# Finer-grained hand-off of embedding pairs and block diagonals between VectorE, ScalarE and TensorE, plus a reordered first MLP layer on the last tile

A Trainium2 kernel in raw Bass, reviewed for correctness before it was run.

## The reference

~~~python
import numpy as np
import jax
import jax.numpy as jnp
def _softmax(x, axis=-1):
    return jax.nn.softmax(x, axis=axis)
def _gelu(x):
    return jax.nn.gelu(x, approximate=True)
def _silu(x):
    return jax.nn.silu(x)
def _sigmoid(x):
    return jax.nn.sigmoid(x)
def _layernorm(x, axis=-1, eps=1e-05):
    m = jnp.mean(x, axis=axis, keepdims=True)
    v = jnp.var(x, axis=axis, keepdims=True)
    return (x - m) / jnp.sqrt(v + eps)
def _scatter_add(tgt, idx, src, axis=0):
    return tgt.at[idx].add(src)
def _segment_sum(src, seg, n):
    return jax.ops.segment_sum(src, seg, n)
kernel_name = 'mk_dlrm_tower_d1_rec_r8_75a49c'
def setup_inputs(seed: int=0):
    np.random.seed(seed)
    _w = jnp.asarray
    def _rec_inputs():
        import jax
        import jax.numpy as jnp
        _tk = jax.random.key(seed)
        dense_ctx = jax.random.normal(jax.random.fold_in(_tk, 190), (1024, 16), jnp.float32)
        ids = jnp.stack([jax.random.randint(jax.random.fold_in(_tk, 200 + f), (1024,), 0, v, jnp.int32) for f, v in enumerate([12500, 1250, 1250, 125000, 1000, 125000, 125000, 1000, 12500, 1000, 1000, 125000, 12500, 12500, 1000, 125000, 125000, 1000, 1000, 1250, 125000, 1000, 12500, 1000, 12500, 1000])], axis=1)
        tbl_0 = 0.05 * jax.random.normal(jax.random.fold_in(_tk, 500 + 0), (12500, 32), jnp.float32)
        tbl_1 = 0.05 * jax.random.normal(jax.random.fold_in(_tk, 500 + 1), (1250, 32), jnp.float32)
        tbl_2 = 0.05 * jax.random.normal(jax.random.fold_in(_tk, 500 + 2), (1250, 32), jnp.float32)
        tbl_3 = 0.05 * jax.random.normal(jax.random.fold_in(_tk, 500 + 3), (125000, 32), jnp.float32)
        tbl_4 = 0.05 * jax.random.normal(jax.random.fold_in(_tk, 500 + 4), (1000, 32), jnp.float32)
        tbl_5 = 0.05 * jax.random.normal(jax.random.fold_in(_tk, 500 + 5), (125000, 32), jnp.float32)
        tbl_6 = 0.05 * jax.random.normal(jax.random.fold_in(_tk, 500 + 6), (125000, 32), jnp.float32)
        tbl_7 = 0.05 * jax.random.normal(jax.random.fold_in(_tk, 500 + 7), (1000, 32), jnp.float32)
        tbl_8 = 0.05 * jax.random.normal(jax.random.fold_in(_tk, 500 + 8), (12500, 32), jnp.float32)
        tbl_9 = 0.05 * jax.random.normal(jax.random.fold_in(_tk, 500 + 9), (1000, 32), jnp.float32)
        tbl_10 = 0.05 * jax.random.normal(jax.random.fold_in(_tk, 500 + 10), (1000, 32), jnp.float32)
        tbl_11 = 0.05 * jax.random.normal(jax.random.fold_in(_tk, 500 + 11), (125000, 32), jnp.float32)
        tbl_12 = 0.05 * jax.random.normal(jax.random.fold_in(_tk, 500 + 12), (12500, 32), jnp.float32)
        tbl_13 = 0.05 * jax.random.normal(jax.random.fold_in(_tk, 500 + 13), (12500, 32), jnp.float32)
        tbl_14 = 0.05 * jax.random.normal(jax.random.fold_in(_tk, 500 + 14), (1000, 32), jnp.float32)
        tbl_15 = 0.05 * jax.random.normal(jax.random.fold_in(_tk, 500 + 15), (125000, 32), jnp.float32)
        tbl_16 = 0.05 * jax.random.normal(jax.random.fold_in(_tk, 500 + 16), (125000, 32), jnp.float32)
        tbl_17 = 0.05 * jax.random.normal(jax.random.fold_in(_tk, 500 + 17), (1000, 32), jnp.float32)
        tbl_18 = 0.05 * jax.random.normal(jax.random.fold_in(_tk, 500 + 18), (1000, 32), jnp.float32)
        tbl_19 = 0.05 * jax.random.normal(jax.random.fold_in(_tk, 500 + 19), (1250, 32), jnp.float32)
        tbl_20 = 0.05 * jax.random.normal(jax.random.fold_in(_tk, 500 + 20), (125000, 32), jnp.float32)
        tbl_21 = 0.05 * jax.random.normal(jax.random.fold_in(_tk, 500 + 21), (1000, 32), jnp.float32)
        tbl_22 = 0.05 * jax.random.normal(jax.random.fold_in(_tk, 500 + 22), (12500, 32), jnp.float32)
        tbl_23 = 0.05 * jax.random.normal(jax.random.fold_in(_tk, 500 + 23), (1000, 32), jnp.float32)
        tbl_24 = 0.05 * jax.random.normal(jax.random.fold_in(_tk, 500 + 24), (12500, 32), jnp.float32)
        tbl_25 = 0.05 * jax.random.normal(jax.random.fold_in(_tk, 500 + 25), (1000, 32), jnp.float32)
        _rk = jax.random.fold_in(_tk, 7)
        W_top1 = 0.0606339 * jax.random.normal(jax.random.fold_in(_tk, 801), (272, 512), jnp.float32)
        W_top2 = 0.0441942 * jax.random.normal(jax.random.fold_in(_tk, 802), (512, 256), jnp.float32)
        W_top3 = 0.0625 * jax.random.normal(jax.random.fold_in(_tk, 803), (256, 1), jnp.float32)
        b_top1 = jnp.zeros((512,), jnp.float32)
        b_top2 = jnp.zeros((256,), jnp.float32)
        return (dense_ctx, ids, tbl_0, tbl_1, tbl_2, tbl_3, tbl_4, tbl_5, tbl_6, tbl_7, tbl_8, tbl_9, tbl_10, tbl_11, tbl_12, tbl_13, tbl_14, tbl_15, tbl_16, tbl_17, tbl_18, tbl_19, tbl_20, tbl_21, tbl_22, tbl_23, tbl_24, tbl_25, W_top1, b_top1, W_top2, b_top2, W_top3)
    dense_ctx, ids, tbl_0, tbl_1, tbl_2, tbl_3, tbl_4, tbl_5, tbl_6, tbl_7, tbl_8, tbl_9, tbl_10, tbl_11, tbl_12, tbl_13, tbl_14, tbl_15, tbl_16, tbl_17, tbl_18, tbl_19, tbl_20, tbl_21, tbl_22, tbl_23, tbl_24, tbl_25, W_top1, b_top1, W_top2, b_top2, W_top3 = _rec_inputs()
    def _L0_rec_setup():
        import jax, jax.numpy as jnp
        import numpy as np
        M_FIELDS = 26
        H1 = 128
        H2 = 128
        BATCH = 256
        EMB_K = 32
        def _cin_layer(x_prev, x0, W, b):
            return jnp.einsum('bik,bjk,hij->bhk', x_prev, x0, W) + b[None, :, None]
        key = jax.random.key(seed)
        k0, k1, k2, k3, k4 = jax.random.split(key, 5)
        inputs = jax.random.normal(k0, (BATCH, M_FIELDS, EMB_K), dtype=jnp.float32)
        W1 = jax.random.normal(k1, (H1, M_FIELDS, M_FIELDS), dtype=jnp.float32) * 0.05
        b1 = jax.random.normal(k2, (H1,), dtype=jnp.float32) * 0.05
        W2 = jax.random.normal(k3, (H2, H1, M_FIELDS), dtype=jnp.float32) * 0.05
        b2 = jax.random.normal(k4, (H2,), dtype=jnp.float32) * 0.05
        return {'inputs': inputs, 'W1': W1, 'b1': b1, 'W2': W2, 'b2': b2}
    _L0_rec_all = _L0_rec_setup()
    _L0_rec_in = {k: v for k, v in _L0_rec_all.items() if k in ('W1', 'b1', 'W2', 'b2')}
    del _L0_rec_all
    return {'dense_ctx': dense_ctx, 'ids': ids, 'tbl_0': tbl_0, 'tbl_1': tbl_1, 'tbl_2': tbl_2, 'tbl_3': tbl_3, 'tbl_4': tbl_4, 'tbl_5': tbl_5, 'tbl_6': tbl_6, 'tbl_7': tbl_7, 'tbl_8': tbl_8, 'tbl_9': tbl_9, 'tbl_10': tbl_10, 'tbl_11': tbl_11, 'tbl_12': tbl_12, 'tbl_13': tbl_13, 'tbl_14': tbl_14, 'tbl_15': tbl_15, 'tbl_16': tbl_16, 'tbl_17': tbl_17, 'tbl_18': tbl_18, 'tbl_19': tbl_19, 'tbl_20': tbl_20, 'tbl_21': tbl_21, 'tbl_22': tbl_22, 'tbl_23': tbl_23, 'tbl_24': tbl_24, 'tbl_25': tbl_25, 'W_top1': W_top1, 'b_top1': b_top1, 'W_top2': W_top2, 'b_top2': b_top2, 'W_top3': W_top3, 'L0_rec_W1': _L0_rec_in['W1'], 'L0_rec_b1': _L0_rec_in['b1'], 'L0_rec_W2': _L0_rec_in['W2'], 'L0_rec_b2': _L0_rec_in['b2']}
def reference(dense_ctx, ids, tbl_0, tbl_1, tbl_2, tbl_3, tbl_4, tbl_5, tbl_6, tbl_7, tbl_8, tbl_9, tbl_10, tbl_11, tbl_12, tbl_13, tbl_14, tbl_15, tbl_16, tbl_17, tbl_18, tbl_19, tbl_20, tbl_21, tbl_22, tbl_23, tbl_24, tbl_25, W_top1, b_top1, W_top2, b_top2, W_top3, L0_rec_W1, L0_rec_b1, L0_rec_W2, L0_rec_b2):
    import jax
    import jax.numpy as jnp
    def _L0_rec_ref(inputs, W1, b1, W2, b2):
        import jax, jax.numpy as jnp
        import numpy as np
        M_FIELDS = 26
        H1 = 128
        H2 = 128
        BATCH = 256
        EMB_K = 32
        def _cin_layer(x_prev, x0, W, b):
            return jnp.einsum('bik,bjk,hij->bhk', x_prev, x0, W) + b[None, :, None]
        x1 = _cin_layer(inputs, inputs, W1, b1)
        x2 = _cin_layer(x1, inputs, W2, b2)
        res = jnp.concatenate([x1, x2], axis=1)
        return jnp.sum(res, axis=-1)
    e = jnp.stack([tbl_0[ids[:, 0]], tbl_1[ids[:, 1]], tbl_2[ids[:, 2]], tbl_3[ids[:, 3]], tbl_4[ids[:, 4]], tbl_5[ids[:, 5]], tbl_6[ids[:, 6]], tbl_7[ids[:, 7]], tbl_8[ids[:, 8]], tbl_9[ids[:, 9]], tbl_10[ids[:, 10]], tbl_11[ids[:, 11]], tbl_12[ids[:, 12]], tbl_13[ids[:, 13]], tbl_14[ids[:, 14]], tbl_15[ids[:, 15]], tbl_16[ids[:, 16]], tbl_17[ids[:, 17]], tbl_18[ids[:, 18]], tbl_19[ids[:, 19]], tbl_20[ids[:, 20]], tbl_21[ids[:, 21]], tbl_22[ids[:, 22]], tbl_23[ids[:, 23]], tbl_24[ids[:, 24]], tbl_25[ids[:, 25]]], axis=1)
    z = _L0_rec_ref(e, L0_rec_W1, L0_rec_b1, L0_rec_W2, L0_rec_b2)
    z = z.reshape(z.shape[0], -1)
    h = jnp.concatenate([z, dense_ctx], axis=1)
    h = jnp.maximum(h @ W_top1 + b_top1, 0.0)
    h = jnp.maximum(h @ W_top2 + b_top2, 0.0)
    y = h @ W_top3
    return y
_drawn_inputs = setup_inputs
def setup_inputs(seed=0):
    import zlib
    import numpy as np
    out = dict(_drawn_inputs(seed))
    spreads = {'b_top1': (0.0, 2.0), 'b_top2': (0.0, 0.8)}
    factors = {'tbl_0': 8.0,
     'tbl_1': 8.0,
     'tbl_2': 8.0,
     'tbl_3': 8.0,
     'tbl_4': 8.0,
     'tbl_5': 8.0,
     'tbl_6': 8.0,
     'tbl_7': 8.0,
     'tbl_8': 8.0,
     'tbl_9': 8.0,
     'tbl_10': 8.0,
     'tbl_11': 8.0,
     'tbl_12': 8.0,
     'tbl_13': 8.0,
     'tbl_14': 8.0,
     'tbl_15': 8.0,
     'tbl_16': 8.0,
     'tbl_17': 8.0,
     'tbl_18': 8.0,
     'tbl_19': 8.0,
     'tbl_20': 8.0,
     'tbl_21': 7.715,
     'tbl_22': 8.0,
     'tbl_23': 8.0,
     'tbl_24': 8.0,
     'tbl_25': 8.0,
     'L0_rec_W1': 8.0,
     'L0_rec_W2': 4.173,
     'dense_ctx': 5.916}
    for name, (base, spread) in spreads.items():
        noise = np.random.default_rng([zlib.crc32(name.encode()), seed]).standard_normal(out[name].shape)
        drawn = base * np.exp(spread * noise) if base else spread * noise
        out[name] = jnp.asarray(drawn.astype(out[name].dtype))
    for name, factor in factors.items():
        out[name] = (out[name] * factor).astype(out[name].dtype)
    return out
~~~

## The kernel before

This version passed the check below.

~~~python
from contextlib import ExitStack
import concourse.bass as bass
from concourse import mybir
F32 = mybir.dt.float32
I32 = mybir.dt.int32
ALU = mybir.AluOpType
ACT = mybir.ActivationFunctionType
def build_tower(nc, dense, ids, tables, w_top1, b_top1, w_top2, b_top2, w_top3, w1, b1, w2, b2, out, gram_rows):
    B, DC = dense.shape
    NF = len(tables)
    K = tables[0].shape[1]
    H = w1.shape[0]
    N1, N2 = w_top1.shape[1], w_top2.shape[1]
    P = 128
    Q = P // K
    NA, NU, NT = 13, 8, 5
    NB = NU + NT
    U0, T0 = NA, NA + NU
    def n_pairs(n):
        return n * (n + 1) // 2
    PA, PB, PT = n_pairs(NA), n_pairs(NB), n_pairs(NT)
    ONE_ROW = PA
    T_ROW = PA + 1
    CUBIC_ROWS = T_ROW + PT
    ROWS = (PB, CUBIC_ROWS + NA)
    L0, L1 = 1 + NA + NU, NF
    COLS = L0 + L1
    WRAP_A, WRAP_T = NA // 2, NT // 2
    SLOT_B = NA + WRAP_A
    SLOT_T = SLOT_B + NB + NU
    SLOTS = SLOT_B + 2 * NB + WRAP_T
    SLOT_L = WRAP_A
    l_order = [(WRAP_A + i) % NA for i in range(NA)] + list(range(NA, NF))
    C_BB = 0
    C_AA = C_BB + PB
    C_B1 = C_AA + PA
    C_TT = C_B1 + 1
    C_AB = C_TT + PT
    C_UU = C_AB + NA * NB
    C_TU = C_UU + NU * NU
    RW = C_TU + NT * NU
    UB = 16
    UNITS = 4
    BT = P // Q
    TILES = B // P
    QUAD = 4
    GRAMS = NA * NF
    NG = -(-GRAMS // P)
    GC = -(-GRAMS // NG)
    VR = max(PB, CUBIC_ROWS)
    C1, C2 = N1 // P, N2 // P
    FILLS_T = BT // QUAD * 2
    VOFF = [(0, l_order[i]) for i in range(NA + NU)] + [(1, f) for f in l_order]
    NV = len(VOFF)
    assert K == 32 and NF == NA + NB and NA % 2 and NB % 2 and NT % 2 and H == P
    assert RW <= 512 and COLS == NV + 1 and NG == 3 and NA == NB and C_AA + VR <= RW
    with ExitStack() as ctx:
        def sb(name, shape, dt=F32):
            return ctx.enter_context(nc.sbuf_tensor(name, shape, dt))
        def sem(name):
            return ctx.enter_context(nc.semaphore(name))
        early = sb("early", [P, NF * NF + 2 * NF * H + RW + GRAMS + TILES * DC + C1 * B])
        moments = early[:, 0:COLS * P]
        cubic_w = sb("cubic_w", [VR, NV, H])
        pairs = sb("pairs", [P, UNITS, UB, sum(ROWS)])
        block_e = sb("block_e", [P, UNITS, UB, Q, 1 + NF])
        rows_e = sb("rows_e", [P, 2, NF * K])
        emb_t = sb("emb_t", [P, SLOTS, BT])
        late = sb("late", [P, NB * RW])
        gram_w = sb("gram_w", [GC, NG + 1, H])
        wt1 = sb("wt1", [P, 3, N1])
        wt2 = sb("wt2", [P, C1, N2])
        wt3 = sb("wt3", [P, C2])
        dense_y = sb("dense_y", [P, B])
        dense_t = dense_y[0:DC, :]
        y_all = dense_y[32:33, :]
        ids_all = sb("ids_all", [P, TILES, NF], I32)
        ids_now = sb("ids_now", [P, 2, NF], I32)
        ident = sb("ident", [P, P])
        bias1 = sb("bias1", [P, C1])
        bias2 = sb("bias2", [P, C2])
        bias_in = sb("bias_in", [P, 2])
        bias_z = sb("bias_z", [P, 2])
        ring = [ctx.enter_context(nc.psum_tensor(f"ring{i}", [P, 512], F32)) for i in range(4)]
        z_bank = [ctx.enter_context(nc.psum_tensor(f"z_bank{i}", [P, 512], F32)) for i in range(2)]
        h2_bank = [ctx.enter_context(nc.psum_tensor(f"h2_bank{i}", [P, 512], F32)) for i in range(2)]
        class Region:
            def __init__(self, base):
                self.base, self.at = base, 0
            def take(self, n):
                self.at += n
                return self.base[:, self.at - n:self.at]
            def take3(self, c, n):
                return self.take(c * n).rearrange("p (c n) -> p c n", n=n)
        pre = Region(early)
        w1_raw = pre.take(NF * NF)
        w2_raw = pre.take(H * NF)
        w2_t = pre.take(NF * H)
        w1_sym = pre.take(RW)
        gram_w_rows = pre.take(GRAMS)
        dense_rows = pre.take3(TILES, DC)
        dense_h = pre.take3(C1, B)
        assert COLS * P <= NF * NF + 2 * NF * H
        cin_a = pairs[:, 2:4].rearrange("p u b r -> p (u b r)")[:, 0:NA * RW]
        cin_b = late[:, 0:NB * RW]
        layers = Region(late)
        gram = layers.take3(NG, P)
        z_sb = layers.take3(2, P)
        h1_sum = layers.take3(C1, P)
        h1_sb = layers.take3(C1, P)
        h2_sb = layers.take3(C2, P)
        def cin(f):
            return (cin_a, f * RW) if f < NA else (cin_b, (f - NA) * RW)
        def needed(f):
            return (C_BB, C_UU) if f < NA else (C_BB, C_TU) if f < T0 else (C_AA, RW)
        pairs_flat = [pairs[:, u].rearrange("p b r -> p (b r)") for u in range(UNITS)]
        block_flat = [block_e[:, u].rearrange("p b q f -> p (b q f)") for u in range(UNITS)]
        RS = sum(ROWS)
        QS = 1 + NF
        emb = emb_t[:].rearrange("p s b -> p (s b)")
        def view(base, off, *dims):
            return bass.AP(base.tensor, base.offset + off, [list(base.ap[0])] + [list(d) for d in dims])
        ids_in = sem("ids_in")
        w1_in, w2_in, b_in, dense_in = sem("w1_in"), sem("w2_in"), sem("b_in"), sem("dense_in")
        mlp_w_in, wt1_dense_in = sem("mlp_w_in"), sem("wt1_dense_in")
        gathered = [[sem(f"gathered_{part}{slot}") for part in "ab"] for slot in range(2)]
        gram_out, gram_in = sem("gram_out"), sem("gram_in")
        y_out = sem("y_out")
        ident0, ident_ready, ids_copied = sem("ident0"), sem("ident_ready"), sem("ids_copied")
        ids_passed = sem("ids_passed")
        slot_free = sem("slot_free")
        emb_ready = sem("emb_ready")
        unit_ready = sem("unit_ready")
        w1_sym_ready, gram_rows_ready = sem("w1_sym_ready"), sem("gram_rows_ready")
        h1_summed = sem("h1_summed")
        sym_step, cin_w_ready, bias_ready = sem("sym_step"), sem("cin_w_ready"), sem("bias_ready")
        begun = sem("begun")
        ring_full = sem("ring_full")
        z_full, h2_full, y_full = sem("z_full"), sem("h2_full"), sem("y_full")
        ring_drained = sem("ring_drained")
        diagonal_ready = sem("diagonal_ready")
        z_ready, h2_ready, y_ready = sem("z_ready"), sem("h2_ready"), sem("y_ready")
        n_w2t = -(-NF // 4)
        n_dense = B // 512
        assert n_dense == 2
        n_v = -(-NV // 4)
        first_dense = 0
        first_w2t = first_dense + n_dense + C1
        first_gw = first_w2t + n_w2t + C1
        first_cin = first_gw + 1
        first_main = first_cin + NF
        first_v = first_main + FILLS_T
        FILLS_U = FILLS_T // 2
        FILLS_K = FILLS_T + C1
        assert first_main % 4 == 0 and FILLS_U % 4 == 0 and FILLS_K % 4 == 0 and n_v % 4 == 0
        CONSTS0 = UNITS + UNITS * Q + 2
        CONSTS = CONSTS0 + 2
        WARM_UP = 9
        MADE_0, MADE_1 = 6, 8 + Q
        def start(k):
            if isinstance(k, int) and k == 0:
                return first_main
            return k * FILLS_K + (first_v + n_v - FILLS_K)
        def end(k):
            return first_v + n_v if isinstance(k, int) and k == 0 else start(k) + FILLS_K
        def layer1_fill(k):
            return end(k) if isinstance(k, int) and k == TILES - 1 else start(k + 1) + FILLS_U
        def batch_rows(k):
            return slice(k * P, (k + 1) * P) if isinstance(k, int) else bass.ds(k * P, P)
        N_SYM = sum(1 + 2 * (n // 2) for n in (NA, NB, NT)) + 4
        N_FIRST = sum(1 + 2 * (n // 2) for n in (NA, NB)) + NT + NB - 1
        N_SECOND = sum(2 * (n // 2) for n in (NA, NB)) + NT - 1
        def diagonal(u, h, q):
            part = slice(q * K, (q + 1) * K)
            return (view(block_flat[u][part], q * QS + 1, [Q * QS, UB], [1, NF]),
                    view(emb[part], SLOT_L * BT + h * UB, [1, UB], [BT, NF]))
        def rotations(n, d):
            return [(0, n, 0)] if d == 0 else [(0, n - d, 0), (n - d, d, n)]
        block = ctx.enter_context(nc.Block())
        @block.sync
        def _(sp):
            sp.dma_start(ids_all[:], ids.rearrange("(t p) f -> p t f", p=P)).then_inc(ids_in, 16)
            sp.dma_start(wt1[0:DC, 2, :], w_top1[2 * P:2 * P + DC, :]).then_inc(wt1_dense_in, 16)
            sp.dma_start(w2_raw, w2.rearrange("h i l -> h (i l)")).then_inc(w2_in, 16)
            sp.dma_start(w1_raw, w1.rearrange("h i j -> h (i j)")).then_inc(w1_in, 16)
            sp.dma_start(bias_in[:, 0:1], b1.rearrange("(h a) -> h a", a=1)).then_inc(b_in, 16)
            sp.dma_start(bias_in[:, 1:2], b2.rearrange("(h a) -> h a", a=1)).then_inc(b_in, 16)
            sp.dma_start(wt1[:, 0:2, :], w_top1[0:2 * P, :].rearrange("(c p) n -> p c n", p=P)).then_inc(mlp_w_in, 16)
            sp.dma_start(wt2[:], w_top2.rearrange("(c p) n -> p c n", p=P)).then_inc(mlp_w_in, 16)
            with nc.allow_non_contiguous_dma(reason="small vectors onto the partitions"):
                sp.dma_start(wt3[:], w_top3.rearrange("(c p) a -> p (c a)", p=P)).then_inc(mlp_w_in, 16)
                sp.dma_start(bias1[:], b_top1.rearrange("(c p) -> p c", p=P)).then_inc(mlp_w_in, 16)
                sp.dma_start(bias2[:], b_top2.rearrange("(c p) -> p c", p=P)).then_inc(mlp_w_in, 16)
            def stack_gram(k):
                sp.wait_ge(ring_drained, end(k))
                src = view(moments[CUBIC_ROWS:ROWS[1]], L0 * P, [P, NF], [1, P])
                sp.dma_start(gram_rows, src).then_inc(gram_out, 16)
                sp.wait_ge(gram_out, k * 16 + 16)
                rows = gram_rows.rearrange("i l b -> (i l) b")
                for c in range(NG):
                    n = min(GC, GRAMS - c * GC)
                    sp.dma_start(gram[0:n, c, :], rows[c * GC:c * GC + n, :]).then_inc(gram_in, 16)
            stack_gram(0)
            with sp.Fori(1, TILES) as k:
                stack_gram(k)
            sp.wait_ge(y_ready, TILES)
            sp.dma_start(out.rearrange("b a -> a b"), y_all).then_inc(y_out, 16)
            sp.wait_ge(y_out, 16)
        @block.gpsimd
        def _(pool):
            nc.gpsimd.memset(ident[:], 0.0).then_inc(ident0, 1)
            pool.wait_ge(ident0, 1)
            nc.gpsimd.affine_select(out=ident[:], in_=ident[:], pattern=[[-1, P]], compare_op=ALU.not_equal,
                                    fill=1.0, base=0, channel_multiplier=1).then_inc(ident_ready, 1)
            pool.sem_inc(slot_free, 2)
            pool.wait_ge(ids_in, 16)
            with pool.Fori(0, TILES // 2) as pair:
                for slot in range(2):
                    pool.wait_ge(slot_free, pair * 2 + slot + 1)
                    nc.gpsimd.tensor_copy(ids_now[:, slot, :], ids_all[:, bass.ds(pair * 2 + slot, 1), :]).then_inc(ids_copied, 1)
                    pool.wait_ge(ids_copied, pair * 2 + slot + 1)
                    pool.sem_inc(ids_passed, 1)
                    for f in range(NF):
                        nc.gpsimd.indirect_dma_start(
                            out=rows_e[:, slot, f * K:(f + 1) * K], out_offset=None, in_=tables[f],
                            in_offset=bass.IndirectOffsetOnAxis(ap=ids_now[:, slot, f:f + 1], axis=0),
                        ).then_inc(gathered[slot][0 if f < NA else 1], 16)
        @block.vector
        def _(dve):
            def add(dst, a, b, signal):
                nc.vector.tensor_tensor(dst, a, b, ALU.add).then_inc(signal, 1)
            def copy(dst, src, signal):
                nc.vector.tensor_copy(dst, src).then_inc(signal, 1)
            def ones_row(u):
                nc.vector.memset(pairs[:, u, :, PB + ONE_ROW:PB + ONE_ROW + 1], 1.0).then_inc(unit_ready, 1)
            for u in range(UNITS):
                nc.vector.memset(block_e[:, u], 0.0).then_inc(unit_ready, 1)
            dve.wait_ge(unit_ready, UNITS)
            for u in range(UNITS):
                for q in range(Q):
                    nc.vector.memset(block_e[q * K:(q + 1) * K, u, :, q, 0:1], 1.0).then_inc(unit_ready, 1)
            for u in range(2):
                ones_row(u)
            dve.wait_ge(w1_in, 16)
            dve.wait_ge(b_in, 32)
            for at, n, f0 in ((C_BB, NB, U0), (C_AA, NA, 0), (C_TT, NT, T0)):
                copy(view(w1_sym, at, [1, n]), view(w1_raw, f0 * (NF + 1), [NF + 1, n]), w1_sym_ready)
                for d in range(1, n // 2 + 1):
                    for i, m, wrap in rotations(n, d):
                        a, b = f0 + i, f0 + i + d - wrap
                        add(view(w1_sym, at + d * n + i, [1, m]), view(w1_raw, a * NF + b, [NF + 1, m]),
                            view(w1_raw, b * NF + a, [NF + 1, m]), w1_sym_ready)
            copy(view(w1_sym, C_B1, [1, 1]), bias_in[:, 0:1], w1_sym_ready)
            add(view(w1_sym, C_AB, [NB, NA], [1, NB]), view(w1_raw, U0, [NF, NA], [1, NB]),
                view(w1_raw, U0 * NF, [1, NA], [NF, NB]), w1_sym_ready)
            add(view(w1_sym, C_TU, [NU, NT], [1, NU]), view(w1_raw, T0 * NF + U0, [NF, NT], [1, NU]),
                view(w1_raw, U0 * NF + T0, [1, NT], [NF, NU]), w1_sym_ready)
            copy(view(w1_sym, C_UU, [NU, NU], [1, NU]), view(w1_raw, U0 * NF + U0, [NF, NU], [1, NU]), w1_sym_ready)
            first = NA - WRAP_A
            copy(view(gram_w_rows, 0, [NF, NA], [1, first]), view(w1_raw, WRAP_A, [NF, NA], [1, first]), gram_rows_ready)
            copy(view(gram_w_rows, first, [NF, NA], [1, WRAP_A]), view(w1_raw, 0, [NF, NA], [1, WRAP_A]), gram_rows_ready)
            add(view(gram_w_rows, NA, [NF, NA], [1, NB]), view(w1_raw, U0, [NF, NA], [1, NB]),
                view(w1_raw, U0 * NF, [1, NA], [NF, NB]), gram_rows_ready)
            nc.vector.tensor_scalar(bias_z[:], bias_in[:], float(K), None, ALU.mult).then_inc(bias_ready, 1)
            def fold(dst, src, signal):
                add(dst, dst, src, signal)
            def cin_view(f, column, *dims):
                part, at = cin(f)
                return view(part, at + column, *dims)
            def first_pass(sig):
                for n, at, own0, l0, nl, ls, xs in ((NA, C_AA, 0, U0, NB, 1, NB), (NB, C_BB, U0, 0, NA, NB, 1)):
                    for d in range(n // 2 + 1):
                        for i, m, wrap in rotations(n, d):
                            j = i + d - wrap
                            fold(cin_view(l0, at + d * n + i, [RW, nl], [1, m]),
                                 cin_view(own0 + j, C_AB + i * xs, [ls, nl], [RW + xs, m]), sig)
                for d in range(NT):
                    fold(tu_cell(d), cin_view(T0 + d, C_TU, [1, NU], [RW + NU, NT - d]), sig)
                for e in range(1, NB):
                    u_lo, u_hi = max(0, NU - e), min(NU - 1, NB - 1 - e)
                    at = e * NB + u_lo if e <= NB // 2 else (NB - e) * NB + e + u_lo
                    m = u_hi - u_lo + 1
                    fold(cin_view(U0, C_BB + at, [RW, NU], [1, m]),
                         cin_view(U0 + e + u_lo, C_UU + u_lo, [NU, NU], [RW + 1, m]), sig)
            def tu_cell(d):
                at = d * NB + NU if d <= NB // 2 else (NB - d) * NB + NU + d
                return cin_view(U0, C_BB + at, [RW, NU], [1, NT - d])
            def second_pass(sig):
                for n, at, own0, l0, nl, ls, xs in ((NA, C_AA, 0, U0, NB, 1, NB), (NB, C_BB, U0, 0, NA, NB, 1)):
                    for d in range(1, n // 2 + 1):
                        for i, m, wrap in rotations(n, d):
                            j = i + d - wrap
                            fold(cin_view(l0, at + d * n + i, [RW, nl], [1, m]),
                                 cin_view(own0 + i, C_AB + j * xs, [ls, nl], [RW + xs, m]), sig)
                for d in range(1, NT):
                    fold(tu_cell(d), cin_view(T0, C_TU + d * NU, [1, NU], [RW + NU, NT - d]), sig)
            def transpose_rows(slot, dst, f, n, signal):
                nc.vector.transpose(view(emb, dst * BT, [1, n * BT]),
                                    rows_e[:, slot, f * K:(f + n) * K]).then_inc(signal, 1)
            def make_pairs(u, h, at, n, s):
                b0 = h * UB
                nc.vector.tensor_tensor(
                    view(pairs_flat[u], at, [RS, UB], [n, n // 2 + 1], [1, n]),
                    view(emb, s * BT + b0, [1, UB], [0, n // 2 + 1], [BT, n]),
                    view(emb, s * BT + b0, [1, UB], [BT, n // 2 + 1], [BT, n]),
                    ALU.mult).then_inc(unit_ready, 1)
            def make_a(slot, gathers, made, tiles, free):
                dve.wait_ge(gathered[slot][0], gathers * NA)
                dve.wait_ge(unit_ready, made)
                transpose_rows(slot, 0, 0, NA, emb_ready)
                transpose_rows(slot, NA, 0, WRAP_A, emb_ready)
                dve.wait_ge(emb_ready, tiles * 4 + 2)
                for h in range(2):
                    u = slot * 2 + h
                    if free is not None:
                        dve.wait_ge(begun, free + h)
                    make_pairs(u, h, PB, NA, 0)
                    copy(view(pairs_flat[u], PB + CUBIC_ROWS, [RS, UB], [1, NA]),
                         view(emb, h * UB, [1, UB], [BT, NA]), unit_ready)
            def make_b(slot, gathers, tiles):
                dve.wait_ge(gathered[slot][1], gathers * NB)
                transpose_rows(slot, SLOT_B, U0, NB, emb_ready)
                transpose_rows(slot, SLOT_B + NB, U0, NB, emb_ready)
                transpose_rows(slot, SLOT_B + 2 * NB, T0, WRAP_T, slot_free)
                dve.wait_ge(emb_ready, tiles * 4 + 4)
                dve.wait_ge(slot_free, tiles + 3)
                for h in range(2):
                    u = slot * 2 + h
                    if h == 1:
                        for q in range(Q):
                            copy(*diagonal(u, h, q), unit_ready)
                    make_pairs(u, h, 0, NB, SLOT_B)
                    make_pairs(u, h, PB + T_ROW, NT, SLOT_T)
            def add_dense(k):
                for m in range(C1):
                    dve.wait_ge(ring_full, layer1_fill(k) + (m + 1))
                    nc.vector.tensor_tensor(h1_sum[:, m, :], ring[m][:, 0:P], dense_h[:, m, batch_rows(k)],
                                            ALU.add).then_inc(h1_summed, 1)
            make_a(0, 16, CONSTS0, 0, None)
            make_b(0, 16, 0)
            dve.wait_ge(ring_drained, first_cin + NF)
            first_pass(sym_step)
            dve.wait_ge(sym_step, N_FIRST)
            second_pass(cin_w_ready)
            dve.wait_ge(ring_drained, first_v + n_v)
            for u in range(2, UNITS):
                ones_row(u)
            make_a(1, 16, CONSTS + MADE_1, 1, None)
            make_b(1, 16, 1)
            add_dense(0)
            with dve.Fori(1, TILES // 2) as pair:
                for slot in range(2):
                    k = pair * 2 + slot
                    make_a(slot, pair * 16 + 16, pair * (2 * MADE_1) + (CONSTS + slot * MADE_1),
                           k, pair * 6 + (3 * slot - 4))
                    make_b(slot, pair * 16 + 16, k)
                    add_dense(k - 1)
            add_dense(TILES - 1)
        @block.tensor
        def _(pe):
            fill = [0]
            def ring_bank():
                n = fill[0]
                fill[0] += 1
                if n >= 4:
                    pe.wait_ge(ring_drained, n - 3)
                return ring[n % 4]
            pe.wait_ge(ident_ready, 1)
            for _ in range(WARM_UP):
                nc.tensor.matmul(ring[3][:, 0:P], ident[:], ident[:], start=True, stop=True)
            pe.wait_ge(dense_in, 16)
            for c in range(n_dense):
                bank = ring_bank()
                for t in range(4):
                    mm = nc.tensor.transpose(bank[0:DC, t * P:(t + 1) * P], dense_rows[:, c * 4 + t, :], ident[:])
                mm.then_inc(ring_full, 1)
            def layer1_dense(c):
                pe.wait_ge(wt1_dense_in, 16)
                pe.wait_ge(ring_drained, first_dense + c + 1)
                for m in range(C1):
                    bank = ring_bank()
                    nc.tensor.matmul(bank[:, :], wt1[0:DC, 2, m * P:(m + 1) * P], dense_t[:, c * 512:(c + 1) * 512],
                                     start=True, stop=True).then_inc(ring_full, 1)
            layer1_dense(0)
            pe.wait_ge(w2_in, 16)
            w2v = w2_raw.rearrange("h (i l) -> h i l", l=NF)
            for c in range(n_w2t):
                bank = ring_bank()
                for f in range(4 * c, min(4 * c + 4, NF)):
                    mm = nc.tensor.transpose(bank[:, (f % 4) * H:(f % 4 + 1) * H], w2v[:, :, f], ident[:])
                mm.then_inc(ring_full, 1)
            layer1_dense(1)
            pe.wait_ge(gram_rows_ready, 3)
            pe.wait_ge(w1_sym_ready, N_SYM)
            bank = ring_bank()
            for c in range(NG):
                n = min(GC, GRAMS - c * GC)
                nc.tensor.transpose(bank[0:n, c * H:(c + 1) * H], gram_w_rows[:, c * GC:c * GC + n], ident[:])
            nc.tensor.transpose(bank[0:PB, NG * H:(NG + 1) * H], w1_sym[:, C_BB:C_BB + PB], ident[:]).then_inc(ring_full, 1)
            pe.wait_ge(ring_drained, first_w2t + n_w2t)
            for f in range(NF):
                bank = ring_bank()
                c0, c1 = needed(f)
                nc.tensor.matmul(bank[:, 0:c1 - c0], w2_t[:, f * H:(f + 1) * H], w1_sym[:, c0:c1],
                                 start=True, stop=True).then_inc(ring_full, 1)
            def transpose_cubic():
                pe.wait_ge(cin_w_ready, N_SECOND)
                for c in range(n_v):
                    n = first_v + c
                    bank = ring[n % 4]
                    pe.wait_ge(ring_drained, n - 3)
                    for v in range(4 * c, min(4 * c + 4, NV)):
                        g, f = VOFF[v]
                        part, at = cin(f)
                        at += C_BB if g == 0 else C_AA
                        mm = nc.tensor.transpose(bank[0:VR, (v % 4) * H:(v % 4 + 1) * H], part[:, at:at + VR], ident[:])
                    mm.then_inc(ring_full, 1)
            def unit_moments(at, off, made, u):
                pe.wait_ge(unit_ready, made)
                for n in range(off, off + FILLS_U):
                    quad, g = (n - off) // 2, n % 2
                    bank = ring[n % 4]
                    pe.wait_ge(ring_drained, at + (n - 3))
                    cols = L0 if g == 0 else L1
                    for b in range(quad * QUAD, (quad + 1) * QUAD):
                        to = b % QUAD * Q * cols
                        mm = nc.tensor.matmul(bank[0:ROWS[g], to:to + Q * cols],
                                              pairs[:, u, b, 0:PB] if g == 0 else pairs[:, u, b, PB:RS],
                                              view(block_flat[u], b * Q * QS + g, [QS, Q], [1, cols]),
                                              start=True, stop=True)
                        if n == off and b == 0:
                            mm.then_inc(begun, 1)
                    mm.then_inc(ring_full, 1)
            def sums(k):
                first = isinstance(k, int) and k == 0
                if not first:
                    pe.wait_ge(ring_drained, end(k))
                for v in range(NV):
                    if first and v % 4 == 0:
                        pe.wait_ge(ring_drained, first_v + v // 4 + 1)
                    g, f = VOFF[v]
                    rows = PB if g == 0 else (CUBIC_ROWS if f >= T0 else T_ROW)
                    mm = nc.tensor.matmul(z_bank[1][:, 0:P], cubic_w[0:rows, v, :], moments[0:rows, (v + 1) * P:(v + 2) * P],
                                          start=(v == 0), stop=(v == NV - 1))
                    if v == 0:
                        mm.then_inc(begun, 1)
                mm.then_inc(z_full, 1)
                nc.tensor.matmul(z_bank[0][:, 0:P], gram_w[0:PB, NG, :], moments[0:PB, 0:P], start=True, stop=False)
                pe.wait_ge(gram_in, k * (16 * NG) + 16 * NG)
                for c in range(NG):
                    rows = min(GC, GRAMS - c * GC)
                    mm = nc.tensor.matmul(z_bank[0][:, 0:P], gram_w[0:rows, c, :], gram[0:rows, c, :],
                                          start=False, stop=(c == NG - 1))
                mm.then_inc(z_full, 1)
                if not (isinstance(k, int) and k == 0):
                    layer3(k - 1)
            def layer1(k):
                for m in range(C1):
                    for part in range(2):
                        if m == 0:
                            pe.wait_ge(z_ready, k * 2 + (part + 1))
                        if part == 0:
                            pe.wait_ge(ring_drained, layer1_fill(k) + (m - 3))
                        mm = nc.tensor.matmul(ring[m][:, 0:P], wt1[:, 1 - part, m * P:(m + 1) * P], z_sb[:, 1 - part, :],
                                              start=(part == 0), stop=(part == 1))
                    mm.then_inc(ring_full, 1)
            def layer2(k):
                for c in range(C1):
                    pe.wait_ge(ring_drained, layer1_fill(k) + (c + 1))
                    for m in range(C2):
                        mm = nc.tensor.matmul(h2_bank[m][:, 0:P], wt2[:, c, m * P:(m + 1) * P], h1_sb[:, c, :],
                                              start=(c == 0), stop=(c == C1 - 1))
                        if c == C1 - 1:
                            mm.then_inc(h2_full, 1)
            def layer3(k):
                for c in range(C2):
                    pe.wait_ge(h2_ready, k * C2 + (c + 1))
                    mm = nc.tensor.matmul(h2_bank[0][32:33, 0:P], wt3[:, c:c + 1], h2_sb[:, c, :],
                                          start=(c == 0), stop=(c == C2 - 1))
                mm.then_inc(y_full, 1)
            def moments_and_layers(k, slot):
                for j in range(2):
                    made = k * MADE_1 + (CONSTS + (MADE_0, MADE_1)[j])
                    if j == 0:
                        pe.wait_ge(diagonal_ready, k * Q + Q)
                    unit_moments(start(k), j * (FILLS_U + C1), made, slot * 2 + j)
                    (layer1, layer2)[j](k - 1)
                sums(k)
            pe.wait_ge(mlp_w_in, 16 * 5)
            for j in range(2):
                pe.wait_ge(diagonal_ready, Q)
                unit_moments(start(0), j * FILLS_U, CONSTS0 + (MADE_0, MADE_1)[j], j)
            transpose_cubic()
            sums(0)
            moments_and_layers(1, 1)
            with pe.Fori(1, TILES // 2) as pair:
                for slot in range(2):
                    moments_and_layers(pair * 2 + slot, slot)
            layer1(TILES - 1)
            layer2(TILES - 1)
            layer3(TILES - 1)
        @block.scalar
        def _(act):
            act.dma_start(dense_rows, dense.rearrange("(t p) c -> p t c", p=P)).then_inc(dense_in, 16)
            def drain(n, dst, rows, cols):
                act.wait_ge(ring_full, n + 1)
                nc.scalar.activation(dst, ring[n % 4][0:rows, 0:cols], ACT.Copy).then_inc(ring_drained, 1)
            n = 0
            for c in range(n_dense):
                drain(n, dense_t[:, c * 512:(c + 1) * 512], DC, 512)
                n += 1
            for m in range(C1):
                drain(n, dense_h[:, m, 0:512], P, 512)
                n += 1
            for c in range(n_w2t):
                w = min(4, NF - 4 * c) * H
                drain(n, w2_t[:, 4 * c * H:4 * c * H + w], P, w)
                n += 1
            for m in range(C1):
                drain(n, dense_h[:, m, 512:1024], P, 512)
                n += 1
            act.wait_ge(ring_full, n + 1)
            for c in range(NG):
                rows = min(GC, GRAMS - c * GC)
                nc.scalar.activation(gram_w[0:rows, c, :], ring[n % 4][0:rows, c * H:(c + 1) * H], ACT.Copy)
            nc.scalar.activation(gram_w[0:PB, NG, :], ring[n % 4][0:PB, NG * H:(NG + 1) * H], ACT.Copy).then_inc(ring_drained, 1)
            n += 1
            for f in range(NF):
                part, at = cin(f)
                c0, c1 = needed(f)
                drain(n, part[:, at + c0:at + c1], P, c1 - c0)
                n += 1
            def first_diagonal(k, slot):
                act.wait_ge(emb_ready, k * 4 + 4)
                for q in range(Q):
                    dst, src = diagonal(slot * 2, 0, q)
                    nc.scalar.activation(dst, src, ACT.Copy).then_inc(diagonal_ready, 1)
            def unit_moments(at, off, h):
                for n in range(off, off + FILLS_U):
                    quad, g = (n - off) // 2, n % 2
                    cols, rows = (L0, L1)[g], ROWS[g]
                    act.wait_ge(ring_full, at + (n + 1))
                    dst = view(moments[0:rows], g * L0 * P + h * UB + quad * QUAD, [BT, Q], [P, cols], [1, QUAD])
                    src = view(ring[n % 4][0:rows, :], 0, [cols, Q], [1, cols], [Q * cols, QUAD])
                    nc.scalar.activation(dst, src, ACT.Copy).then_inc(ring_drained, 1)
            def sums(k):
                for c in (1, 0):
                    act.wait_ge(z_full, k * 2 + (2 - c))
                    nc.scalar.activation(z_sb[:, c, :], z_bank[c][:, 0:P], ACT.Identity,
                                         bias=bias_z[:, c:c + 1]).then_inc(z_ready, 1)
                if not (isinstance(k, int) and k == 0):
                    layer3(k - 1)
            def layer1(k):
                for m in range(C1):
                    act.wait_ge(h1_summed, k * C1 + (m + 1))
                    nc.scalar.activation(h1_sb[:, m, :], h1_sum[:, m, :], ACT.Relu,
                                         bias=bias1[:, m:m + 1]).then_inc(ring_drained, 1)
            def layer2(k):
                for m in range(C2):
                    act.wait_ge(h2_full, k * C2 + (m + 1))
                    nc.scalar.activation(h2_sb[:, m, :], h2_bank[m][:, 0:P], ACT.Relu,
                                         bias=bias2[:, m:m + 1]).then_inc(h2_ready, 1)
            def layer3(k):
                act.wait_ge(y_full, k + 1)
                nc.scalar.activation(y_all[:, batch_rows(k)], h2_bank[0][32:33, 0:P],
                                     ACT.Copy).then_inc(y_ready, 1)
            def tile_after(k, slot):
                first_diagonal(k, slot)
                sums(k - 1)
                for j in range(2):
                    unit_moments(start(k), j * (FILLS_U + C1), j)
                    (layer1, layer2)[j](k - 1)
            act.wait_ge(bias_ready, 1)
            act.wait_ge(mlp_w_in, 16 * 5)
            first_diagonal(0, 0)
            for j in range(2):
                unit_moments(start(0), j * FILLS_U, j)
            cw = cubic_w[:].rearrange("p v h -> p (v h)")
            for c in range(n_v):
                w = min(4, NV - 4 * c) * H
                drain(first_v + c, cw[:, 4 * c * H:4 * c * H + w], VR, w)
            tile_after(1, 1)
            with act.Fori(1, TILES // 2) as pair:
                for slot in range(2):
                    tile_after(pair * 2 + slot, slot)
            sums(TILES - 1)
            layer1(TILES - 1)
            layer2(TILES - 1)
            layer3(TILES - 1)
_TABLES = [f"tbl_{f}" for f in range(26)]
_INS = ["dense_ctx", "ids"] + _TABLES + ["W_top1", "b_top1", "W_top2", "b_top2", "W_top3",
                                         "L0_rec_W1", "L0_rec_b1", "L0_rec_W2", "L0_rec_b2"]
def kernel(**inputs):
    import numpy as _np
    import concourse.bacc as _bacc
    from concourse import mybir as _mybir
    from concourse.bass_utils import run_bass_kernel_spmd as _run
    nc = _bacc.Bacc("TRN2", target_bir_lowering=False, num_devices=1)
    arrays, aps = {}, {}
    for name in _INS:
        a = _np.ascontiguousarray(inputs[name])
        arrays[f"in_{name}_dram"] = a
        aps[name] = nc.dram_tensor(f"in_{name}_dram", a.shape, _mybir.dt.from_np(a.dtype), kind="ExternalInput").ap()
    out = nc.dram_tensor("out_0_dram", (inputs["dense_ctx"].shape[0], 1), _mybir.dt.float32, kind="ExternalOutput").ap()
    gram_rows = nc.dram_tensor("gram_rows", (13, 26, 128), _mybir.dt.float32, kind="Internal").ap()
    build_tower(nc, aps["dense_ctx"], aps["ids"], [aps[t] for t in _TABLES], aps["W_top1"], aps["b_top1"],
                aps["W_top2"], aps["b_top2"], aps["W_top3"], aps["L0_rec_W1"], aps["L0_rec_b1"],
                aps["L0_rec_W2"], aps["L0_rec_b2"], out, gram_rows)
    r = _run(nc, [arrays], core_ids=[0])
    return r.results[0]["out_0_dram"]
~~~

## The change

The change lets TensorE begin a tile's moment matmuls earlier. VectorE makes the first half of the B pairs as soon as the needed transposes land, then the T pairs, then the second half, and TensorE waits for each piece separately. The block diagonal is filled in two parts, so the part over the A fields no longer waits for the B gathers. On the last tile, `layer1` runs all its first-half matmuls before the second half of z is needed.

~~~diff
--- before.py
+++ after.py
@@ -155,9 +155,10 @@
         assert first_main % 4 == 0 and FILLS_U % 4 == 0 and FILLS_K % 4 == 0 and n_v % 4 == 0
         CONSTS0 = UNITS + UNITS * Q + 2
         CONSTS = CONSTS0 + 2
         WARM_UP = 9
-        MADE_0, MADE_1 = 6, 8 + Q
+        MADE_A = 4 + Q
+        MADE = MADE_A + 3 + Q + 2
         def start(k):
             if isinstance(k, int) and k == 0:
                 return first_main
             return k * FILLS_K + (first_v + n_v - FILLS_K)
@@ -169,12 +170,12 @@
             return slice(k * P, (k + 1) * P) if isinstance(k, int) else bass.ds(k * P, P)
         N_SYM = sum(1 + 2 * (n // 2) for n in (NA, NB, NT)) + 4
         N_FIRST = sum(1 + 2 * (n // 2) for n in (NA, NB)) + NT + NB - 1
         N_SECOND = sum(2 * (n // 2) for n in (NA, NB)) + NT - 1
-        def diagonal(u, h, q):
-            part = slice(q * K, (q + 1) * K)
-            return (view(block_flat[u][part], q * QS + 1, [Q * QS, UB], [1, NF]),
-                    view(emb[part], SLOT_L * BT + h * UB, [1, UB], [BT, NF]))
+        def diagonal(u, h, q, part):
+            lanes = slice(q * K, (q + 1) * K)
+            return (view(block_flat[u][lanes], q * QS + 1 + part * NA, [Q * QS, UB], [1, NA]),
+                    view(emb[lanes], (SLOT_L + part * NA) * BT + h * UB, [1, UB], [BT, NA]))
         def rotations(n, d):
             return [(0, n, 0)] if d == 0 else [(0, n - d, 0), (n - d, d, n)]
         block = ctx.enter_context(nc.Block())
         @block.sync
@@ -296,42 +297,47 @@
                     fold(tu_cell(d), cin_view(T0, C_TU + d * NU, [1, NU], [RW + NU, NT - d]), sig)
             def transpose_rows(slot, dst, f, n, signal):
                 nc.vector.transpose(view(emb, dst * BT, [1, n * BT]),
                                     rows_e[:, slot, f * K:(f + n) * K]).then_inc(signal, 1)
-            def make_pairs(u, h, at, n, s):
-                b0 = h * UB
+            def make_pairs(u, h, at, n, s, first=0, count=UB):
+                b0 = h * UB + first
                 nc.vector.tensor_tensor(
-                    view(pairs_flat[u], at, [RS, UB], [n, n // 2 + 1], [1, n]),
-                    view(emb, s * BT + b0, [1, UB], [0, n // 2 + 1], [BT, n]),
-                    view(emb, s * BT + b0, [1, UB], [BT, n // 2 + 1], [BT, n]),
+                    view(pairs_flat[u], first * RS + at, [RS, count], [n, n // 2 + 1], [1, n]),
+                    view(emb, s * BT + b0, [1, count], [0, n // 2 + 1], [BT, n]),
+                    view(emb, s * BT + b0, [1, count], [BT, n // 2 + 1], [BT, n]),
                     ALU.mult).then_inc(unit_ready, 1)
             def make_a(slot, gathers, made, tiles, free):
                 dve.wait_ge(gathered[slot][0], gathers * NA)
                 dve.wait_ge(unit_ready, made)
                 transpose_rows(slot, 0, 0, NA, emb_ready)
                 transpose_rows(slot, NA, 0, WRAP_A, emb_ready)
-                dve.wait_ge(emb_ready, tiles * 4 + 2)
+                dve.wait_ge(emb_ready, tiles * 5 + 2)
                 for h in range(2):
                     u = slot * 2 + h
                     if free is not None:
                         dve.wait_ge(begun, free + h)
                     make_pairs(u, h, PB, NA, 0)
                     copy(view(pairs_flat[u], PB + CUBIC_ROWS, [RS, UB], [1, NA]),
                          view(emb, h * UB, [1, UB], [BT, NA]), unit_ready)
+                for q in range(Q):
+                    copy(*diagonal(slot * 2 + 1, 1, q, 0), unit_ready)
             def make_b(slot, gathers, tiles):
                 dve.wait_ge(gathered[slot][1], gathers * NB)
                 transpose_rows(slot, SLOT_B, U0, NB, emb_ready)
-                transpose_rows(slot, SLOT_B + NB, U0, NB, emb_ready)
-                transpose_rows(slot, SLOT_B + 2 * NB, T0, WRAP_T, slot_free)
-                dve.wait_ge(emb_ready, tiles * 4 + 4)
+                transpose_rows(slot, SLOT_B + NB, U0, NU, emb_ready)
+                dve.wait_ge(emb_ready, tiles * 5 + 4)
+                u = slot * 2
+                make_pairs(u, 0, 0, NB, SLOT_B, 0, UB // 2)
+                transpose_rows(slot, SLOT_T, T0, NT, emb_ready)
+                transpose_rows(slot, SLOT_T + NT, T0, WRAP_T, slot_free)
+                dve.wait_ge(emb_ready, tiles * 5 + 5)
                 dve.wait_ge(slot_free, tiles + 3)
-                for h in range(2):
-                    u = slot * 2 + h
-                    if h == 1:
-                        for q in range(Q):
-                            copy(*diagonal(u, h, q), unit_ready)
-                    make_pairs(u, h, 0, NB, SLOT_B)
-                    make_pairs(u, h, PB + T_ROW, NT, SLOT_T)
+                make_pairs(u, 0, PB + T_ROW, NT, SLOT_T)
+                make_pairs(u, 0, 0, NB, SLOT_B, UB // 2, UB // 2)
+                for q in range(Q):
+                    copy(*diagonal(u + 1, 1, q, 1), unit_ready)
+                make_pairs(u + 1, 1, 0, NB, SLOT_B)
+                make_pairs(u + 1, 1, PB + T_ROW, NT, SLOT_T)
             def add_dense(k):
                 for m in range(C1):
                     dve.wait_ge(ring_full, layer1_fill(k) + (m + 1))
                     nc.vector.tensor_tensor(h1_sum[:, m, :], ring[m][:, 0:P], dense_h[:, m, batch_rows(k)],
@@ -344,15 +350,15 @@
             second_pass(cin_w_ready)
             dve.wait_ge(ring_drained, first_v + n_v)
             for u in range(2, UNITS):
                 ones_row(u)
-            make_a(1, 16, CONSTS + MADE_1, 1, None)
+            make_a(1, 16, CONSTS + MADE, 1, None)
             make_b(1, 16, 1)
             add_dense(0)
             with dve.Fori(1, TILES // 2) as pair:
                 for slot in range(2):
                     k = pair * 2 + slot
-                    make_a(slot, pair * 16 + 16, pair * (2 * MADE_1) + (CONSTS + slot * MADE_1),
+                    make_a(slot, pair * 16 + 16, pair * (2 * MADE) + (CONSTS + slot * MADE),
                            k, pair * 6 + (3 * slot - 4))
                     make_b(slot, pair * 16 + 16, k)
                     add_dense(k - 1)
             add_dense(TILES - 1)
@@ -414,12 +420,15 @@
                         part, at = cin(f)
                         at += C_BB if g == 0 else C_AA
                         mm = nc.tensor.transpose(bank[0:VR, (v % 4) * H:(v % 4 + 1) * H], part[:, at:at + VR], ident[:])
                     mm.then_inc(ring_full, 1)
-            def unit_moments(at, off, made, u):
-                pe.wait_ge(unit_ready, made)
+            def unit_moments(at, off, made, h, u):
                 for n in range(off, off + FILLS_U):
                     quad, g = (n - off) // 2, n % 2
+                    if h == 0 and (quad, g) in ((0, 0), (0, 1), (UB // QUAD // 2, 0)):
+                        pe.wait_ge(unit_ready, made + (MADE_A + 1 + (g if quad == 0 else 2)))
+                    if h == 1 and n == off:
+                        pe.wait_ge(unit_ready, made + MADE)
                     bank = ring[n % 4]
                     pe.wait_ge(ring_drained, at + (n - 3))
                     cols = L0 if g == 0 else L1
                     for b in range(quad * QUAD, (quad + 1) * QUAD):
@@ -454,17 +463,20 @@
                 mm.then_inc(z_full, 1)
                 if not (isinstance(k, int) and k == 0):
                     layer3(k - 1)
             def layer1(k):
-                for m in range(C1):
-                    for part in range(2):
-                        if m == 0:
-                            pe.wait_ge(z_ready, k * 2 + (part + 1))
-                        if part == 0:
-                            pe.wait_ge(ring_drained, layer1_fill(k) + (m - 3))
-                        mm = nc.tensor.matmul(ring[m][:, 0:P], wt1[:, 1 - part, m * P:(m + 1) * P], z_sb[:, 1 - part, :],
-                                              start=(part == 0), stop=(part == 1))
-                    mm.then_inc(ring_full, 1)
+                steps = [(m, part) for m in range(C1) for part in range(2)]
+                if isinstance(k, int) and k == TILES - 1:
+                    steps.sort(key=lambda step: step[1])
+                for m, part in steps:
+                    if m == 0:
+                        pe.wait_ge(z_ready, k * 2 + (part + 1))
+                    if part == 0:
+                        pe.wait_ge(ring_drained, layer1_fill(k) + (m - 3))
+                    mm = nc.tensor.matmul(ring[m][:, 0:P], wt1[:, 1 - part, m * P:(m + 1) * P], z_sb[:, 1 - part, :],
+                                          start=(part == 0), stop=(part == 1))
+                    if part == 1:
+                        mm.then_inc(ring_full, 1)
             def layer2(k):
                 for c in range(C1):
                     pe.wait_ge(ring_drained, layer1_fill(k) + (c + 1))
                     for m in range(C2):
@@ -479,18 +491,17 @@
                                           start=(c == 0), stop=(c == C2 - 1))
                 mm.then_inc(y_full, 1)
             def moments_and_layers(k, slot):
                 for j in range(2):
-                    made = k * MADE_1 + (CONSTS + (MADE_0, MADE_1)[j])
                     if j == 0:
-                        pe.wait_ge(diagonal_ready, k * Q + Q)
-                    unit_moments(start(k), j * (FILLS_U + C1), made, slot * 2 + j)
+                        pe.wait_ge(diagonal_ready, k * (2 * Q) + 2 * Q)
+                    unit_moments(start(k), j * (FILLS_U + C1), k * MADE + CONSTS, j, slot * 2 + j)
                     (layer1, layer2)[j](k - 1)
                 sums(k)
             pe.wait_ge(mlp_w_in, 16 * 5)
             for j in range(2):
-                pe.wait_ge(diagonal_ready, Q)
-                unit_moments(start(0), j * FILLS_U, CONSTS0 + (MADE_0, MADE_1)[j], j)
+                pe.wait_ge(diagonal_ready, 2 * Q)
+                unit_moments(start(0), j * FILLS_U, CONSTS0, j, j)
             transpose_cubic()
             sums(0)
             moments_and_layers(1, 1)
             with pe.Fori(1, TILES // 2) as pair:
@@ -530,12 +541,12 @@
                 c0, c1 = needed(f)
                 drain(n, part[:, at + c0:at + c1], P, c1 - c0)
                 n += 1
             def first_diagonal(k, slot):
-                act.wait_ge(emb_ready, k * 4 + 4)
-                for q in range(Q):
-                    dst, src = diagonal(slot * 2, 0, q)
-                    nc.scalar.activation(dst, src, ACT.Copy).then_inc(diagonal_ready, 1)
+                for part in range(2):
+                    act.wait_ge(emb_ready, k * 5 + (part + 2))
+                    for q in range(Q):
+                        nc.scalar.activation(*diagonal(slot * 2, 0, q, part), ACT.Copy).then_inc(diagonal_ready, 1)
             def unit_moments(at, off, h):
                 for n in range(off, off + FILLS_U):
                     quad, g = (n - off) // 2, n % 2
                     cols, rows = (L0, L1)[g], ROWS[g]
~~~

## The check

The check is the build for the chip, then a run in the instruction-level simulator with its race detector on. The run must end, and the outputs must be finite and agree with the reference within bounds. The ways it can end:

A. it passes
B. a data race: two accesses to the same memory (SBUF, PSUM or DRAM) that nothing orders, a PSUM bank conflict among them
C. a semaphore race: a wait that different increments can meet, or an increment or clear that is not ordered with a wait and can change what the wait sees
D. deadlock or hang: instructions wait on each other for ever, whether the build finds the cycle, the simulator stops, or the run times out
E. NaN or inf turns up in an output or on the way
F. wrong values: finite, but they differ from the reference by more than the check allows
G. a read of memory that was never written or still holds another tile's data, or an access out of bounds
H. the build refuses the kernel: no space, an operand or instruction that the hardware rules do not allow, or a check of the builder such as low-precision accumulation
I. the chip stops the program with an error

## The review, before the run

Sizes: NA = NB = 13, NU = 8, NT = 5, Q = 4, UB = 16, QUAD = 4, FILLS_U = 8, C1 = 4, TILES = 8.

**`unit_ready` counts.** The constants give 4 + 16 + 2 = 22 = CONSTS0, and two more `ones_row` memsets make CONSTS = 24. `make_a` adds 2 pairs, 2 copies and 4 diagonal copies, which is 8 = MADE_A. `make_b` adds first half, T pairs, second half, 4 diagonals and 2 pairs, which is 9. The total of 17 equals MADE. TensorE waits at `made` + 9, + 10 and + 11 for (quad 0, g 0), (quad 0, g 1) and (quad 2, g 0). These match first half, T pairs and second half in emission order. Unit 1 waits for `made + MADE`. Tile 0 uses CONSTS0 and later tiles use `k * MADE + CONSTS`, consistent with the `make_a` arguments.

**`emb_ready` counts.** Each tile gives 2 + 2 + 1 = 5. `make_a` waits for 5k+2, and `make_b` for 5k+4 and 5k+5. ScalarE waits for 5k+2 before slots 6..18 and 5k+3 before slots 19..31. `slot_free` still rises once per tile, on the last transpose, so the gather into `rows_e` cannot overtake.

**Slots.** B pairs read slots 19..37, and the first two B transposes fill 19..39. T pairs read 40..46, filled by the NT and WRAP_T transposes, both waited for. The two diagonal parts cover block columns 1..13 and 14..26, so nothing is left unwritten.

**Reuse of `block_e` and `pairs`.** The odd unit's part-0 diagonal now comes in `make_a`, but after `dve.wait_ge(begun, free + h)` with h = 1, which is 3k−3. That is the first `sums` matmul of tile k−2, behind every read of that unit. ScalarE's even-unit write follows its own drains of tile k−1, so TensorE is past tile k−2. Tiles 0 and 1 use their `block_e` units for the first time, after the memsets were waited for.

**Reuse of `emb`.** Tile k+1's transposes follow `add_dense(k-1)`. Its `ring_full` wait is met only after TensorE passed `diagonal_ready` at `k * (2 * Q) + 2 * Q`, so both ScalarE parts have been read. Tile 0 is covered by the wait on `first_v + n_v`. VectorE's own reads are covered by `dve.wait_ge(unit_ready, made)`.

**Partial unit reads.** This place deserves the least trust. TensorE reads rows 0..90 of b = 0..3 while VectorE may be writing T rows 183..197 of all 16 b, and later b = 8..15. The elements are disjoint, though the strided spans interleave. The earlier version has interleaved, disjoint accesses in `first_pass`, with a wait only before the overlapping second pass. That suggests overlap is judged by element, although it is same-engine evidence.

**Last `layer1`.** The sort gives (0..3, part 0), then (0..3, part 1). Four open accumulation groups sit in four separate ring banks; by the Trainium skill's PSUM page, a starting matmul clears bits only in its own bank. The wait at (0,0) covers `z_sb[:, 1]`, and the wait at (0,1) covers `z_sb[:, 0]`. `ring_full` rises in m order, as `add_dense` expects. `sums(7)` already waited for `end(7)`, so all four banks are drained.

**Deadlock.** Between its partial signals VectorE waits only on its own transposes. Its `begun` wait needs `sums(k-2)`, and `add_dense(k-1)` comes after everything `unit_moments(k)` unit 0 requires. No cycle appears.

**Build and numerics.** The access patterns keep their rank, and the half count shifts input by `first` and output by `first * RS`. Both VectorE inputs of each pair start at partition 0. No old `MADE_0`/`MADE_1` or four-per-tile count remains. The arithmetic and each bank's accumulation order are unchanged.

Chances: A 89%, B 4%, C 1%, D 2%, E 0.5%, F 1.5%, G 0.5%, H 1%, I 0.5%.

Forecast: A

## The result

The version passed the check.

## Why

The version before the change passed the same check, so the risk lies in the new counts, the partial waits, the earlier diagonal copies and the sorted `layer1`. No run with a part left out is shown. What follows rests on the lines and on the pass.

**Partial waits on a unit.** Starting from its base, a tile's `unit_ready` increments come in this order: 8 from `make_a`, first half of the B pairs (9th), T pairs (10th), second half (11th), four diagonal copies (12th to 15th), and two pair instructions of the odd unit (16th and 17th). TensorE waits with `made + (MADE_A + 1 + (g if quad == 0 else 2))`, that is +9, +10 and +11, and with `made + MADE`, that is +17. The first half covers b = 0..7, which is quads 0 and 1, so the third wait belongs at quad 2, where it stands. If the T pairs had been issued after the second half, the tenth increment would have let TensorE read T rows not yet made.

**The base from tile to tile.** Tile 0 starts at CONSTS0 = 22. The two later `ones_row` memsets move the base to CONSTS = 24, and each tile adds MADE = 17. With MADE one too small, the odd unit's wait in tile 0 would already be met one increment early, and the waits of later tiles would be early by a growing margin.

**Elements still being written.** TensorE may read columns 0..90 of one unit for b = 0..3 while VectorE writes columns 183..197, and later columns 0..90 for b = 8..15. Nothing orders these pairs of accesses and nothing needs to, because they share no element. Without the third wait, quad 2 would have read b = 8..11 unordered with their writer.

**The even unit's diagonal.** ScalarE now waits for `k * 5 + (part + 2)`. Part 0 reads slots 6..18, filled by the first two transposes. Part 1 reads slots 19..31, filled by the third. The earlier wait still covers the `block_e` memsets, since `dve.wait_ge(unit_ready, made)` stands before the first transpose. TensorE waits for `k * (2 * Q) + 2 * Q`. With the old `k * Q + Q`, part 0 alone would have released tile 0.

**The odd unit's diagonal.** Its part 0 moved into `make_a`, but after `dve.wait_ge(begun, free + h)`. At h = 1 this is 3k−3, the first `sums` matmul of tile k−2, issued after that unit's last read. A second guard covers the same reuse: VectorE reaches `make_a` of tile k (k of 2 or more) only after `add_dense(k - 2)`, whose `ring_full` wait needs `layer1(k - 2)`, which TensorE issues after that `sums`.

**Reuse of `emb`.** Tile 1's transposes stand behind the `ring_drained` wait at `first_v + n_v`, which ScalarE meets only after tile 0's diagonal copies. For k of 1 or more, the transposes of tile k+1 follow `add_dense(k - 1)`. Its `ring_full` value is reached only after TensorE has passed the `diagonal_ready` wait of tile k, so both ScalarE parts have been read.

**Last `layer1`.** The stable sort opens four accumulation groups in four separate ring banks. By the Trainium skill's PSUM page, a starting matmul clears bits only in its own bank. `if part == 1:` keeps the increment on the finished sum, in order of m. An increment at part 0 would have released `add_dense` on half a sum.

The evidence does not settle how the race detector treats interleaved strided ranges in general, nor how much time the change saves (not run).

## On a chip

A run on the chip is not shown, and neither is the time gained. The code's counts name particular VectorE results only if they finish in issue order; the Trainium skill's PSUM page calls that queue strict FIFO and says increments attached to engine instructions fire on completion, which supports the scheme without testing this kernel.

## The review in hindsight

The forecast of A was right. The deciding step was setting the emission order beside the wait values: "These match first half, T pairs and second half in emission order." Together with the sum of 17 per tile, this closes the main risk.

The review put its least trust in TensorE reading a unit that VectorE is still writing, and rightly showed the elements to be disjoint. Its support from `first_pass` was same-engine only, as it said; the pass now covers the cross-engine case for these patterns.

One small gap is real. ScalarE's part-0 copies, which read slots 6..18, may run beside the transposes into slots 19..46, and its part-1 copies, which read slots 19..31, beside those into slots 32..46; the review did not state that these reads stay clear of the writes. Its own slot figures would have shown it.

## What to carry to other kernels

When one wait on a counter that a single compute engine raises is split into several, list the producer's increments in issue order, number them from the tile's base, and check that each wait names the last piece its reader touches. Recompute the per-tile total and every base that uses it, including a first tile with a different base. When a copy moves earlier, check again that the wait protecting the buffer's previous reader, and the one covering its initial fill, still stand in front of it.
